# A change to a kernel

A Trainium2 kernel in Tile. Each change is traced through the code before it is run; then its result is given, and at the end why.

## The inputs

From the reference program:

~~~python
kernel_name = 'mk_conv_attn_hybrid_d2_conv_nchw96_99bd79'
~~~

The reference program's inputs, by name, type and shape:

~~~text
x: float32 [32, 96, 56, 56]
L0_conv_w1: float32 [576, 96]
L0_conv_g1: float32 [576]
L0_conv_b1: float32 [576]
L0_conv_m1: float32 [576]
L0_conv_v1: float32 [576]
L0_conv_wdw: float32 [576, 1, 3, 3]
L0_conv_gdw: float32 [576]
L0_conv_bdw: float32 [576]
L0_conv_mdw: float32 [576]
L0_conv_vdw: float32 [576]
L0_conv_w2: float32 [96, 576]
L0_conv_g2: float32 [96]
L0_conv_b2: float32 [96]
L0_conv_m2: float32 [96]
L0_conv_v2: float32 [96]
L1_attn_w1: float32 [192, 96]
L1_attn_bn1_gamma: float32 [192]
L1_attn_bn1_beta: float32 [192]
L1_attn_bn1_mean: float32 [192]
L1_attn_bn1_var: float32 [192]
L1_attn_r: float32 [192, 192]
L1_attn_i: float32 [192, 192]
L1_attn_rb: float32 [192]
L1_attn_ib: float32 [192]
L1_attn_w2: float32 [96, 192]
L1_attn_bn2_gamma: float32 [96]
L1_attn_bn2_beta: float32 [96]
L1_attn_bn2_mean: float32 [96]
L1_attn_bn2_var: float32 [96]
L1_ffn_W1: float32 [384, 96]
L1_ffn_b1: float32 [384]
L1_ffn_W2: float32 [96, 384]
L1_ffn_b2: float32 [96]
~~~

## The kernel

This version passes the check below. Parts that the changes do not touch are left out, as marked.

~~~python
import heapq
from contextlib import ExitStack
import numpy as np
import concourse.bass as bass
import concourse.tile as tile
from concourse import mybir
from concourse.masks import make_identity
from concourse._compat import with_exitstack
F32 = mybir.dt.float32
F16 = mybir.dt.float16
BF16 = mybir.dt.bfloat16
F8 = mybir.dt.float8e5
# ... lines 13 to 16 left out
C = 96
HD = 576
S = 56
NT = S * S
HA = 192
HF = 384
SK = 2 * S
NP = S // 2
R = 28
XR = R + 1
W = R * S
XW = XR * S
NK = 4
G = 7
RP = R // 2
EPS = 1e-5
KD = SK + 2
TAPS = [(0, 0)] + [(a, b) for a in (-1, 0, 1) for b in (-1, 0, 1) if (a, b) != (0, 0)]
def dft_constants():
# ... lines 36 to 43 left out
    wa = np.zeros((2, S, 2, 2, NP))
    for b in range(2):
        wa[b, :, b] = a1
    wb = np.zeros((2, S, NP, 2, S))
# ... lines 48 to 59 left out
    wb = wb.reshape(2, NP, 2, NP, 2, S).transpose(0, 2, 1, 3, 4, 5)
    q = t * S * np.outer(n, n)
    wc = np.zeros((2, S, 2, S))
    wc[0, :, 0], wc[1, :, 0] = np.cos(q), -np.sin(q)
    wc[0, :, 1], wc[1, :, 1] = np.sin(q), np.cos(q)
    ws = np.zeros((2, S, 2, S))
    ws[0, :NP, 0], ws[1, :NP, 0] = np.cos(p0).T, -np.sin(p0).T
    ws[1, 0, 0] = sign
# ... lines 68 to 97 left out
        self.take, self.give, self.late = take, give, late
        self.rank, self.at = rank, at
        self.left = len(after)
        self.next = []
        for a in after:
            a.next.append(self)
class Plan:
    LATE = {"PE": 0.23, "ACT": 0.18, "DVE": 0.15}
# ... lines 106 to 111 left out
    def step(self, engine, cost, emit, after=(), take=(), give=(), late=None, rank=None):
        late = self.LATE.get(engine, 0.1) if late is None else late
        if rank is None:
            rank = self.now
            self.now += self.pace
        s = Step(engine, cost, emit, list(after), list(take), list(give), late, rank, len(self.steps))
        self.steps.append(s)
        return s
    def emit(self):
        ready = {s.engine: [] for s in self.steps}
        idle = dict.fromkeys(ready, True)
        for s in self.steps:
            if not s.left:
                heapq.heappush(ready[s.engine], (s.rank, s.at, s))
        events, count, left = [(0.0, 0, None, None)], 1, len(self.steps)
        while events:
            now = events[0][0]
            while events and events[0][0] <= now:
                _, _, engine, s = heapq.heappop(events)
                if engine:
                    idle[engine] = True
                elif s:
                    for b in s.give:
                        self.free[b] += 1
                    for n in s.next:
                        n.left -= 1
                        if not n.left:
                            heapq.heappush(ready[n.engine], (n.rank, n.at, n))
            for engine, heap in ready.items():
# ... lines 141 to 143 left out
                while heap:
                    item = heapq.heappop(heap)
                    s = item[2]
                    short = {b for b in s.take if self.free[b] < s.take.count(b)}
                    if short or wanted.intersection(s.take):
                        wanted |= short
                        passed.append(item)
# ... lines 151 to 156 left out
                    heapq.heappush(events, (now + s.cost, count, engine, None))
                    heapq.heappush(events, (now + s.cost + s.late, count + 1, None, s))
                    count += 2
# ... lines 160 to 164 left out
def tile_kernel(ctx: ExitStack, tc: tile.TileContext, d: dict, out: bass.AP):
    nc = tc.nc
    nimg = d["x"].shape[0]
    x = d["x"].rearrange("i c a b -> i c (a b)")
    const = ctx.enter_context(tc.tile_pool(name="const", bufs=1))
    psa = ctx.enter_context(tc.tile_pool(name="psa", bufs=3, space=PSUM))
    psw = ctx.enter_context(tc.tile_pool(name="psw", bufs=1, space=PSUM))
    dram = ctx.enter_context(tc.tile_pool(name="scratch", bufs=2, space=DRAM))
    def psum():
        return psa.tile([128, 2, 512], F32, name="ps", tag="ps")
    def slots(ps):
        return ps.rearrange("p j (q w) -> p (j q) w", w=128)
    def cst(shape, name, dt=F32):
        return const.tile(shape, dt, name=name, tag=name)
    def newton(o, s, v, tmp):
        nc.vector.reciprocal(o, s)
# ... lines 181 to 227 stand in the diff
    b2q = cst([C, 1], "b2q")
    band = cst([128, 2, 3, 128], "band")
    gd = cst([KD, G, C], "gd")
# ... lines 231 to 309 stand in the diff
            nc.tensor.matmul(
                ps[0:1, 0, 0:C],
                lhsT=prb[0 : 128 - 64 * j, j : j + 1],
                rhs=w2a[0 : 128 - 64 * j, j, :],
# ... lines 314 to 352 stand in the diff
    HALVES = ((0, 4), (4, G))
    plan = Plan(
        {
            "ps": 3, "pw": 1, "hs": 3, "acc": 7, "product": 3, "hl0": 1, "hl1": 1, "al": 2,
            "xt": 1, "norma": 2, "brief": 3, "xnT": 1, "z": 2, "ya": 1, "wb": 1, "yb": 2,
            "V": 2, "eo": 3, "real": 1, "wd": 1, "gd": 1, "tt": 2, "normf": 2, "u8": 1, "uT": 1,
            "h8": 1, "h16": 2, "y16": 1, "ydr": 4, "gdr": 3, "tdr": 4,
        }
    )
    step = plan.step
    def pe(n, m, passes):
        return passes * max(0.838 * n, 0.872 * m) / 1000
    def act(n, columns=0, source=0.05):
        return source + 0.835 * n / 1000 + 0.093 * columns
    def dve(n, fixed=0.13):
# ... lines 368 to 373 stand in the diff
        def load():
            xs[img, s] = xs_ring[n % 3]
            at = base[s] * S
            nc.sync.dma_start(out=xs[img, s][0:C, :], in_=x[img, :, at : at + XW])
        after = []
        if n >= 3:
            i, t = divmod(n - 3, 2)
            after = [read[i, t], strips[i, t, "hl"]]
        loaded[img, s] = step("SP", 0.1, load, after, late=dma(C * XW), rank=16 * n - 24)
    def unit(img, s, k):
        n = (2 * img + s) * NK + k
# ... lines 385 to 387 left out
        def weight(dr, dc):
            at = 3 * (dr + 1) + dc + 1
            return wdw[:, k, at : at + 1]
        def expand(h):
            def mm():
                if h == 0:
                    u["hs"] = w2.tile([128, XR, S], F32, name="hs", bufs=3)
                u[h] = psum()
                for j in range(2):
                    at = (2 * h + j) * QW
                    nc.tensor.matmul(
                        u[h][:, j, 0:QW],
                        lhsT=w1T[:, 128 * k : 128 * (k + 1)],
                        rhs=xs[img, s][0:C, at : at + QW],
# ... lines 402 to 404 left out
            def evict():
                flat = u["hs"].rearrange("p r c -> p (r c)")
                nc.scalar.activation(
# ... lines 408 to 410 left out
                    bias=b1[:, k : k + 1],
                )
            after = [loaded[img, s]] if h == 0 else [u["first"]]
            e = u["first"] = step("PE", pe(QW, 128, 4), mm, after, ["ps"] + ["hs"] * (h == 0), rank=4 * n + OFF[0] + h)
            return step("ACT", act(2 * QW, 1), evict, [e], [], ["ps"], rank=4 * n + OFF[0] + h)
        e = [expand(0), expand(1)]
        def begin():
            acc[img, s, k] = w1.tile([128, R, S], F32, name="acc", bufs=7)
            nc.scalar.activation(
# ... lines 420 to 422 left out
                scale=weight(up, 0),
                bias=bd[:, k : k + 1],
            )
        def span(dr, dc):
            return max(0, -(o + dr)), min(R, XR - o - dr), max(0, -dc), S - max(0, dc)
        def product(dr):
            def f():
                ra, rb, _, _ = span(dr, 0)
                u["p", dr] = w1.tile([128, R, S], F32, name="product", bufs=3)
                nc.scalar.activation(
                    u["p", dr][:, ra:rb, :], u["hs"][:, ra + o + dr : rb + o + dr, :], AF.Copy, scale=weight(dr, 0)
                )
            return f
        def tap(dr, dc):
            def f():
                ra, rb, ca, cb = span(dr, dc)
                src = u["hs"][:, ra + o + dr : rb + o + dr, ca + dc : cb + dc]
                dst = acc[img, s, k][:, ra:rb, ca:cb]
                nc.vector.scalar_tensor_tensor(dst, src, weight(dr, dc), dst, ALU.mult, ALU.add)
            return f
        def add(to, dr):
            def f():
                ra, rb, _, _ = span(dr, 0)
                t = acc[img, s, k] if to is None else u["p", to]
                nc.gpsimd.dma_start(
                    out=t[:, ra:rb, :].rearrange("p r c -> p (r c)"),
                    in_=u["p", dr][:, ra:rb, :].rearrange("p r c -> p (r c)"),
                    accum_op=ALU.add,
                )
# ... lines 452 to 456 left out
        rest = [q for q in TAPS[1:] if q != (up, 0)]
# ... lines 458 to 460 left out
        for at, q in enumerate(rest):
# ... lines 462 to 466 left out
        ready[img, s, k] = step("ACT", act(W, 0, 0.09), finish, [t], rank=4 * n + OFF[3])
    def last_channels(img, s):
        plan.job(32 * img + 16 * s + START["last"], PACE["last"])
        u = {}
        H = hl[s]
        row = R * s - base[s]
        whole = slice(1 - s, RP + 1 - s)
        def expand():
            xv = xs[img, s].rearrange("p (r c) -> p r c", c=S)
            u["e"] = psum()
            def mm(i, j, at, n):
                a = row + at
                nc.tensor.matmul(
                    u["e"][64 * i : 64 * i + 64, j, (0 if n == 7 else 392) : (392 if n == 7 else 448)],
                    lhsT=w1T[:, NK * 128 :],
# ... lines 482 to 490 left out
            else:
                mm(0, 1, 2 * RP - 1, 1)
        def evict():
            bias = b1[:, NK : NK + 1]
            nc.scalar.activation(
                H[:, whole, :].rearrange("p (j r) c -> p j (r c)", j=2), u["e"][:, :, 0:392], AF.Relu, bias=bias
            )
            at = slice(64 - 64 * s, 128 - 64 * s)
            nc.scalar.activation(
                H[at, RP * s, :], u["e"][at, s, 392:448], AF.Relu, bias=bias[at, :]
            )
        e = step("PE", pe(392, 128, 4) + 0.12, expand, [loaded[img, s]], ["ps", f"hl{s}"])
        strips[img, s, "hl"] = e
        a = step("ACT", act(784, 1) + act(S, 1), evict, [e], [], ["ps"])
        def strip(o, j):
            def f():
                if o == j == 0:
                    acc[img, s, NK] = w1.tile([128, RP, S], F32, name="al", bufs=2)
                    u["d"] = psum()
                pv = u["d"][:, o, 0 : 7 * S].rearrange("p (r c) -> p r c", c=S)
                for dc in (0, -1, 1):
                    ca, cb = max(0, -dc), S - max(0, dc)
                    for t in range(2):
                        at, q = 64 * t, 7 * t + j
                        nc.tensor.matmul(
                            pv[at : at + 64, :, ca:cb],
                            lhsT=band[:, j, dc + 1, 64 * o : 64 * o + 64],
                            rhs=H[:, q : q + 7, ca + dc : cb + dc],
                            start=(j == 0 and dc == 0),
                            stop=(j == 1 and dc == 1),
                            skip_group_check=True,
                        )
            return f
        def finish():
            nc.scalar.activation(
                acc[img, s, NK].rearrange("p (r o) c -> p o r c", o=2),
                u["d"][:, :, 0 : 7 * S].rearrange("p o (r c) -> p o r c", c=S),
                AF.Relu,
                bias=bd[:, NK : NK + 1],
            )
        t = []
# ... lines 532 to 538 stand in the diff
            take = tokens.get("take", []) if n == 0 else []
            give = tokens.get("give", []) if n == len(steps) - 1 else []
            t = [step("DVE", 0.08, f, t, take, give, rank=plan.now)]
            plan.now += CHAIN * plan.pace
        return t
    def norm(u, tag, n, p, after, shift, give):
        stt = nc.vector.scalar_tensor_tensor
        def sums():
            u["st"] = w2.tile([p, n, 6], F32, name=f"st{tag}")
            u["w"], u["sd"], u["d"], u["r"], *m = (
                w2.tile([p, n], F32, name=f"{v}{tag}") for v in ("w", "sd", "d", "r") + ("m",) * shift
# ... lines 550 to 556 left out
        def both(name, at, op):
            return lambda: nc.vector.tensor_tensor(u[name], u["st"][:, :, at], u["st"][:, :, at + 3], op)
        def root():
            nc.scalar.activation(u["sd"], u["w"], AF.Sqrt, scale=1.0 / C)
        t = [step("DVE", 1.12, sums, after, [f"norm{tag}"])]
        if n > G:
            t.append(step("DVE", 1.12, more, t))
        first = [both("d", 1, ALU.subtract), both("w", 2, ALU.add)] + [both("m", 1, ALU.add)] * shift
        t = chain(t, first[:1]) + [s for f in first[1:] for s in chain(t, [f])]
        t = chain(
            t,
            [
                lambda: stt(u["d"], u["d"], C / 4.0, u["d"], ALU.mult, ALU.mult),
                lambda: stt(u["w"], u["d"], C * EPS, u["w"], ALU.add, ALU.add),
# ... lines 571 to 579 left out
        if shift:
            last.append(lambda: stt(u["m"], u["m"], -0.5, u["r"], ALU.mult, ALU.mult))
        return chain(t, last, give=give)
    sent, turns = {}, {}
    def front(img, s):
# ... lines 585 to 587 left out
        def conv(i):
            def f():
                if i == 0:
                    if s == 0:
                        ydr[img] = dram.tile([NP, SK, HA], F32, name="ydr", bufs=4)
                        tdr[img] = dram.tile([2, SK, RP * C], F32, name="tdr", bufs=4)
                    u["t"] = w1.tile([SK, RP, C], F32, name="xt")
                def add(n, t, src, rhs, rows=slice(None), **k):
                    nc.tensor.matmul(
                        u["pw"][0:SK, t, n % 4, 0:C],
                        lhsT=src[rows, (G * t + n) * SK : (G * t + n + 1) * SK],
# ... lines 599 to 602 left out
                if i % 4 == 0:
                    u["pw"] = psw.tile([128, 2, 4, 128], F32, name="pw", tag="pw")
                    n = min(4, G - i)
                    for t in range(2):
                        for m in range(i, i + n):
                            src = xs[img, s][:, x0 : x0 + W]
                            add(m, t, src, ident[0:C, 0:C], start=(m == i), stop=False, is_transpose=True)
                        nc.tensor.matmul(
                            u["pw"][0:SK, t, 0:n, 0:C],
                            lhsT=ones,
                            rhs=shb[:, 0:n, :],
# ... lines 614 to 617 left out
                for t in range(2):
                    for k in range(NK):
                        src = acc[img, s, k].rearrange("p r c -> p (r c)")
                        add(i, t, src, w2T[:, k, :], start=False, stop=False)
                if i in (3, 6):
                    last = acc[img, s, NK].rearrange("p r c -> p (r c)")
                    for n in range(i - i % 4, i + 1):
                        for t in range(2):
                            rows = slice(64 * t, 64 * t + 64)
                            nc.tensor.matmul(
                                u["pw"][0:SK, t, n % 4, 0:C],
                                lhsT=last[rows, n * SK : (n + 1) * SK],
                                rhs=w2T[rows, NK, :],
                                start=False,
                                stop=True,
                                skip_group_check=True,
                            )
            return f
        def evict(a, b):
            def f():
                nc.scalar.activation(
                    u["t"].rearrange("p (t i) c -> p t i c", t=2)[:, :, a:b, :],
                    u["pw"][0:SK, :, 0 : b - a, 0:C],
                    AF.Copy,
                )
# ... lines 643 to 649 stand in the diff
            cost = pe(C, SK, 16) + n * (pe(C, SK, 2) + 0.08)
            if i in (3, 6):
                cost += pe(C, SK, 2 * (i % 4 + 1))
            t = [
                step(
                    "PE",
                    cost,
                    conv(i),
                    t,
                    ["pw"] * (i % 4 == 0) + ["xt"] * (i == 0) + ["ydr", "tdr"] * (s == 0 and i == 0),
# ... lines 660 to 662 left out
            if i in (3, 6):
                a = i - i % 4
                ev.append(step("ACT", act((i + 1 - a) * 2 * C), evict(a, i + 1), t, [], ["pw"]))
        read[img, s] = t[0]
        sent[img, s] = step("SP", 0.1, keep, ev, late=dma(2 * SK * G * C) + 1)
        t = norm(u, "a", RP, SK, ev, False, [])
        for j in range(2):
            mixer_in(img, s, j, u, t)
    def mixer_in(img, s, j, v, after):
        h = 2 * s + j
        u = {}
        def scale():
# ... lines 675 to 681 stand in the diff
            for q in range(G):
                nc.tensor.transpose(pv[0:C, q, 0:SK], u["xn"][:, q, :], ident[0:SK, 0:SK])
        def turned():
            nc.scalar.activation(
                xnT[0:C, :].rearrange("p (q w) -> p q w", w=SK), slots(u["ps"])[0:C, 0:G, 0:SK], AF.Copy
            )
        t = step("PE", pe(SK, C, G), turn, [t], ["ps", "xnT"], ["brief"])
        t = step("ACT", act(G * SK), turned, [t], [], ["ps"])
        def project(i, a, b):
            def f():
                u["p", i] = psum()
                u["z", i] = w2.tile([SK, 4, HA], F32, name="z")
                pv = u["p", i].rearrange("p j (q w) -> p (j q) w", w=256)
                for q in range(a, b):
                    nc.tensor.matmul(
                        pv[0:SK, q - a, 0:HA],
                        lhsT=xnT[:, q * SK : (q + 1) * SK],
                        rhs=watt,
                        start=True,
                        stop=True,
                    )
            return f
        def bend(i, a, b):
            def f():
                pv = u["p", i].rearrange("p j (q w) -> p (j q) w", w=256)
                nc.scalar.activation(u["z", i][:, 0 : b - a, :], pv[0:SK, 0 : b - a, 0:HA], AF.Relu)
            return f
        def spread(i, a, b):
            def f():
                if i == 0:
                    u["ya"] = w1.tile([SK, G, HA], F32, name="ya")
                u["y", i] = psum()
                for j, q in enumerate(range(0, b - a, 2)):
                    e = min(q + 2, b - a)
                    nc.tensor.matmul(
                        u["y", i][0:SK, j, 0 : (e - q) * HA], lhsT=wa, rhs=u["z", i][:, q:e, :], start=True, stop=True
                    )
            return f
        def gather(i, a, b):
            def f():
                ps, ya = u["y", i], u["ya"]
                pv = ps[0:SK, :, 0 : 2 * HA].rearrange("p j (q h) -> p j q h", h=HA)
                if b - a == 4:
                    nc.scalar.activation(
                        ya[:, a:b, :].rearrange("p (j q) h -> p j (q h)", j=2), ps[0:SK, :, 0 : 2 * HA], AF.Copy
                    )
                else:
                    nc.scalar.activation(ya[:, a : a + 2, :], pv[:, 0, :, :], AF.Copy)
                    nc.scalar.activation(ya[:, a + 2 : b, :], pv[:, 1, 0 : b - a - 2, :], AF.Copy)
            return f
        ends = []
        for i, (a, b) in enumerate(HALVES):
            n = b - a
            p = step("PE", pe(HA, SK, 2 * n), project(i, a, b), [t], ["ps", "z"], ["xnT"] * i)
            p = step("ACT", act(n * HA), bend(i, a, b), [p], [], ["ps"])
            p = step("PE", pe(HA, SK, 2 * n), spread(i, a, b), [p] + ends, ["ps"] + ["ya"] * (i == 0), ["z"])
            ends = ends + [step("ACT", act(n * HA, 0, 0.05 + 0.05 * i), gather(i, a, b), [p], [], ["ps"])]
        def send():
            yv = ydr[img].rearrange("g (ri b p) h -> ri b g (p h)", ri=2, b=2)
            for b in range(2):
                for ri in range(2):
                    at = b * S + ri * NP
                    nc.sync.dma_start(
                        out=yv[ri, b, :, h * G * HA : (h + 1) * G * HA],
                        in_=u["ya"][at : at + NP, :, :].rearrange("p q h -> p (q h)"),
                    )
        sent[img, "y", h] = step("SP", 0.3, send, ends, [], ["ya"], late=dma(SK * G * HA))
    def mid(img, half):
        g0 = 2 * G * half
        plan.job(32 * img + START["mid"] + 16 * half, PACE["mid"])
        u = {}
        def matrix():
            u["wb"] = w1.tile([SK, 2 * G, SK], F32, name="wb")
            nc.sync.dma_start(
                out=u["wb"].rearrange("p k m -> p (k m)"), in_=d["wb"][:, g0 * SK : (g0 + 2 * G) * SK]
            )
        def load(t):
            def f():
                u["yb", t] = w2.tile([SK, G, HA], F32, name="yb")
                nc.sync.dma_start(
# ... lines 762 to 768 stand in the diff
            for t in range(2)
        ]
        def spread(part):
            def f():
                u["V", part] = w2.tile([128, G, 2, S], F32, name="V")
                u["eo", part] = w1.tile([128, G, 2, S], F32, name="eo", bufs=3)
                u["X", part] = psum()
                pv = slots(u["X", part])
                for q in range(G):
                    for s in range(2) if part == 2 else (part,):
                        if part == 2:
                            o, lhsT = pv[64 * s : 64 * s + 64, q, 0:SK], u["yb", s][:, q, 128:HA]
                        else:
                            o, lhsT = pv[:, q, 0:SK], u["yb", s][:, q, 0:128]
                        nc.tensor.matmul(o, lhsT=lhsT, rhs=u["wb"][:, G * s + q, :], start=True, stop=True)
            return f
        real = half == 0
        def weigh(part):
            def f():
                j = part // 2
                rd, im, rb, ib = (cw[:, j, n : n + 1] for n in range(4))
                V = u["V", part]
                Xv = slots(u["X", part])[:, 0:G, 0:SK].rearrange("p q (r w) -> p q r w", r=2)
                nc.scalar.activation(V[:, :, 0, :], Xv[:, :, 1, :], AF.Identity, scale=im, bias=rb)
                nc.scalar.activation(V[:, :, 1, :], Xv[:, :, 0, :], AF.Identity, scale=im, bias=ib)
                if real and part != 1:
                    u["real", part] = w1.tile([128, 2], F32, name=f"real{j}")
                    nc.scalar.activation(u["real", part], Xv[:, 0, :, 0], AF.Relu, scale=rd, bias=rb)
            return f
        def combine(part, op):
            def f():
                rd = cw[:, part // 2, 0:1]
                X = slots(u["X", part])[:, 0:G, 0:SK]
                V = u["V", part].rearrange("p q r w -> p q (r w)")
                to = V
                if op == ALU.subtract:
                    to = u["b", part] = w1.tile([128, G, SK], F32, name="sb", tag="brief", bufs=3)
                nc.vector.scalar_tensor_tensor(to, X, rd, V, ALU.mult, op)
            return f
        def bend(part):
            def f():
                nc.scalar.activation(u["V", part], u["V", part], AF.Relu)
            return f
        def fold(part):
            def f():
                j = part // 2
                a, e = u["V", part], u["eo", part]
                b = u["b", part].rearrange("p q (r w) -> p q r w", r=2)
                nc.vector.scalar_tensor_tensor(
                    e[:, :, 0, :], b[:, :, 0, :], m2rb[:, j : j + 1], a[:, :, 0, :], ALU.max, ALU.add
                )
                nc.vector.scalar_tensor_tensor(
                    e[:, :, 1, :], b[:, :, 1, :], 0.0, a[:, :, 1, :], ALU.min, ALU.add
                )
            return f
        def place(part):
            def f():
                n = 64 if part == 2 else 128
                nc.vector.tensor_copy(u["eo", part][0:n, 0, :, 0], u["real", part][0:n, :])
            return f
        folds = []
        for part in (0, 2, 1):
            r = real and part != 1
            need = [w] + (yb if part == 2 else [yb[part]])
# ... lines 833 to 861 left out
            def f():
                for q in range(G):
                    nc.tensor.matmul(
                        slots(u["P", t])[0:SK, q, 0:C],
                        lhsT=u["eo", t][:, q, :, :].rearrange("p r w -> p (r w)"),
                        rhs=w2a[:, 0, :],
                        start=False,
                        stop=True,
                        skip_group_check=True,
                    )
            return f
        def projected(t):
            def f():
                u["p", t] = w1.tile([SK, G * C], F32, name="pj", tag="brief", bufs=3)
                nc.scalar.activation(
                    u["p", t].rearrange("p (q c) -> p q c", c=C), slots(u["P", t])[0:SK, 0:G, 0:C], AF.Copy
                )
# ... lines 879 to 881 left out
            def f():
                p = u["p", t]
                ps = u["I", t] = psum()
                if half == 0 and t == 0:
                    nc.tensor.matmul(ps[0:SK, 0, 0:C], lhsT=ws, rhs=p[:, 0:C], start=True, stop=True)
                    nc.tensor.matmul(ps[0:SK, 0, C:n], lhsT=wc, rhs=p[:, C:n], start=True, stop=True)
                else:
                    nc.tensor.matmul(ps[0:SK, 0, 0:n], lhsT=wc, rhs=p[:, 0:n], start=True, stop=True)
                nc.tensor.matmul(ps[0:SK, 1, 0:n], lhsT=wc, rhs=p[:, n:], start=True, stop=True)
            return f
        def inverted(t):
            def f():
                if (img, "g") not in sent:
                    gdr[img] = dram.tile([NP, SK, C], F32, name="gdr", bufs=3)
                    sent[img, "g"] = True
                u["g", t] = w1.tile([SK, G * C], F32, name="gc", tag="brief", bufs=3)
                nc.scalar.activation(
                    u["g", t].rearrange("p (j w) -> p j w", j=2), u["I", t][0:SK, :, 0:n], AF.Copy
                )
            return f
        def send(t):
            def f():
                gv = gdr[img].rearrange("p (b ri g) c -> ri (p b) (g c)", b=2, ri=2)
                at = (g0 + G * t) * C
                for ri in range(2):
                    nc.sync.dma_start(out=gv[ri, :, at : at + G * C], in_=u["g", t][S * ri : S * (ri + 1), :])
# ... lines 908 to 918 left out
    def back(img, h):
# ... lines 920 to 925 left out
        def load():
            nc.sync.dma_start(
                out=gd[0:SK, :, :], in_=gdr[img][G * h : G * (h + 1)].rearrange("q p c -> p q c")
            )
# ... lines 930 to 932 left out
        after = [sent[img, "g", half, t] for half in range(2) for t in range(2)]
        loads = [
# ... lines 935 to 952 left out
        def quantize(a, b):
            def f():
                if a == 0:
                    u["u8"] = w1.tile([SK, G, C], F8, name="u8")
                for q in range(a, b):
                    nc.scalar.activation(
                        u["u8"][:, q, :],
                        u["t"][:, q, :],
                        AF.Identity,
                        scale=u["r"][:, q : q + 1],
                        bias=u["m"][:, q : q + 1],
                        saturate=False,
                    )
# ... lines 966 to 973 left out
        def turned():
            u["uT"] = w1.tile([C, G * SK], F8, name="uT")
            nc.scalar.activation(
# ... lines 977 to 979 left out
                saturate=False,
# ... lines 981 to 984 left out
            def f():
                if c == 0:
                    u["h8"] = w1.tile([128, 3, G * SK], F8, name="h8")
                u["h", c] = w2.tile([128, G * SK], F16, name="h16")
                u["H", c] = psum()
                for j in range(2):
                    nc.tensor.matmul(
                        u["H", c][:, j, 0:n],
                        lhsT=w1q[:, 128 * c : 128 * (c + 1)],
                        rhs=u["uT"][:, n * j : n * (j + 1)],
                        start=True,
                        stop=True,
                    )
            return f
        def copied(c):
            def f():
                nc.scalar.activation(u["h", c].rearrange("p (j w) -> p j w", j=2), u["H", c][:, :, 0:n], AF.Copy)
            return f
        def bend(c):
            def f():
                nc.vector.tensor_scalar(u["h", c], u["h", c], b1q[:, c : c + 1], 0.0, ALU.add, ALU.max)
            return f
        def quantized(c):
            def f():
                nc.scalar.activation(u["h8"][:, c, :], u["h", c], AF.Copy, saturate=False)
# ... lines 1010 to 1077 left out
def layouts(i):
# ... lines 1079 to 1084 left out
    bn = [hidden(i[p + n]) for n in ("g1", "b1", "m1", "v1", "gdw", "bdw", "mdw", "vdw")]
    cols = [i[p + n] for n in ("g2", "b2", "m2", "v2")]
    cols += [i[a + n] for n in ("bn2_gamma", "bn2_beta", "bn2_mean", "bn2_var")] + [i[f + "b2"]]
    wdw = np.asarray(i[p + "wdw"])[:, 0].swapaxes(1, 2).reshape(HD, 9)
    given = {
# ... lines 1090 to 1113 left out
def kernel(**inputs):
# ... lines 1115 to 1117 left out
    given = layouts(inputs)
# ... lines 1119 to 1130 left out
~~~

## The check

Each version is built for the chip and then run in the instruction-level simulator with its race detector on. The run must end, and the outputs must be finite and agree with the reference within bounds. A version can fail by a data race, a semaphore race, a deadlock, NaN or inf, wrong values, a read of memory that it has not written, or a refusal by the build. The simulator fills memory that was never written with NaN and refuses most reads of bytes that still belong to an earlier tile. Tile gives a tile its slot at its first write; tiles of one tag take their slots in the order in which the code first writes them, while other ready work may be reordered; a deadlock over slots is found when the kernel is built.

## Change 1, to the kernel above

~~~diff
--- before.py
+++ after.py
@@ -181,47 +181,25 @@
         nc.vector.tensor_mul(tmp, o, o)
         nc.vector.scalar_tensor_tensor(tmp, tmp, -0.5, v, ALU.mult, ALU.mult)
         nc.vector.scalar_tensor_tensor(o, tmp, 1.5, o, ALU.add, ALU.mult)
+    w2 = ctx.enter_context(tc.tile_pool(name="w2", bufs=2))
+    w1 = ctx.enter_context(tc.tile_pool(name="w1", bufs=1))
     ident = cst([128, 128], "ident")
-    make_identity(nc, ident)
     ident16 = cst([C, C], "ident16", F16)
-    nc.vector.tensor_copy(ident16, ident[0:C, 0:C])
     ident8 = cst([SK, SK], "ident8", F8)
-    nc.vector.tensor_copy(ident8, ident[0:SK, 0:SK], saturate=False)
-    def load(shape, name, src, dt=F32):
-        t = cst(shape, name, dt)
-        nc.sync.dma_start(out=t, in_=src)
-        return t
-    w1T = load([C, HD], "w1T", d["w1T"])
+    w1T = cst([C, HD], "w1T")
     w2T = cst([128, NK + 1, C], "w2T")
-    nc.sync.dma_start(
-        out=w2T[:, 0:NK, :], in_=d["w2T"][0 : NK * 128, :].rearrange("(k p) c -> p k c", p=128)
-    )
-    for s in range(2):
-        nc.sync.dma_start(out=w2T[64 * s : 64 * s + 64, NK, :], in_=d["w2T"][NK * 128 :, :])
-    wdw = load([128, NK + 1, 9], "wdw", d["wdw"])
+    wdw = cst([128, NK + 1, 9], "wdw")
     watt = cst([C + 1, HA], "watt")
-    nc.sync.dma_start(out=watt[0:C, :], in_=d["a_w1T"])
     w2a = cst([128, 2, C], "w2a")
-    nc.sync.dma_start(out=w2a[:, 0, :], in_=d["a_w2T"][0:128, :])
-    for s in range(2):
-        nc.sync.dma_start(out=w2a[64 * s : 64 * s + 64, 1, :], in_=d["a_w2T"][128:, :])
     cw = cst([128, 2, 4], "cw")
-    for n, v in enumerate((d["rd"], d["id"], d["bias"][0], d["bias"][1])):
-        v = v.rearrange("(p o) -> p o", o=1)
-        nc.sync.dma_start(out=cw[:, 0, n : n + 1], in_=v[0:128])
-        for s in range(2):
-            nc.sync.dma_start(out=cw[64 * s : 64 * s + 64, 1, n : n + 1], in_=v[128:])
-    wa = load([SK, SK], "wa", d["wa"])
-    wc = load([SK, SK], "wc", d["wc"])
-    ws = load([SK, SK], "ws", d["ws"])
+    wa = cst([SK, SK], "wa")
+    wc = cst([SK, SK], "wc")
+    ws = cst([SK, SK], "ws")
     b1 = cst([128, NK + 1], "b1")
     bd = cst([128, NK + 1], "bd")
     m2rb = cst([128, 2], "m2rb")
-    eps = cst([128, 1], "eps")
-    nc.vector.memset(eps, EPS)
     shb = cst([3, 4, C], "shb", BF16)
     ones = cst([3, SK], "ones", BF16)
-    nc.vector.memset(ones, 1.0)
     w1q = cst([C, HF], "w1q", F8)
     w2q = cst([128, 3, C], "w2q", F8)
     b1q = cst([128, 3], "b1q")
@@ -231,79 +209,136 @@
     xnT = cst([C + 1, G * SK], "xnT")
     xs_ring = [cst([C, XW], f"xs{j}") for j in range(3)]
     hl = [cst([128, RP + 1, S], f"hl{s}") for s in range(2)]
-    nc.vector.memset(hl[0][0:64, 0, :], 0.0)
-    nc.vector.memset(hl[1][64:128, RP, :], 0.0)
+    scratch = [w1.tile([128, G * SK], F32, name="eo", bufs=3) for _ in range(3)]
+    scratch += [w2.tile([128, G * SK], F32, name="V") for _ in range(2)]
+    scratch.append(w1.tile([SK, 2 * G * SK], F32, name="wb"))
+    scratch += [w2.tile([SK, G * HA], F32, name="yb") for _ in range(2)]
+    used = [0] * len(scratch)
+    def tmp(p, n, dt=F32):
+        words = n if dt == F32 else n // 2
+        t = next(j for j, v in reversed([*enumerate(scratch)]) if v.shape[0] >= p and used[j] + words <= v.shape[1])
+        v = scratch[t][0:p, used[t] : used[t] + words]
+        used[t] += words
+        return v if dt == F32 else v.bitcast(dt)
+    def load(queue, o, src):
+        queue.dma_start(out=o, in_=src)
+        return o
+    def row(queue, name, n, p):
+        return load(queue, tmp(p, n), d[name].partition_broadcast(p))
+    def column(queue, at):
+        with nc.allow_non_contiguous_dma(reason="96 numbers"):
+            return load(queue, tmp(1, C), d["cols"][:, at : at + 1].rearrange("c o -> o c"))
+    vec = load(nc.sync, tmp(128, 8 * (NK + 1)), d["bn"].rearrange("p v k -> p (v k)"))
+    vec = vec.rearrange("p (v k) -> p v k", v=8)
+    load(nc.sync, w1T, d["w1T"])
+    load(nc.sync, wdw, d["wdw"])
+    make_identity(nc, ident)
     nc.gpsimd.memset(xnT[C : C + 1, :], 1.0)
-    with tc.tile_pool(name="setup", bufs=1) as sp:
-        def row(name, n, p):
-            t = sp.tile([p, n], F32, name=f"row_{name}")
-            nc.sync.dma_start(out=t, in_=d[name].partition_broadcast(p))
-            return t
-        def column(at):
-            t = sp.tile([1, C], F32, name=f"col_{at}")
-            with nc.allow_non_contiguous_dma(reason="96 numbers"):
-                nc.sync.dma_start(out=t, in_=d["cols"][:, at : at + 1].rearrange("c o -> o c"))
-            return t
-        def scale_of(g, v, shape, name):
-            s = sp.tile(shape, F32, name=f"s_{name}")
-            tmp = sp.tile(shape, F32, name=f"t_{name}")
-            q = sp.tile(shape, F32, name=f"q_{name}")
-            nc.vector.tensor_scalar_add(v, v, EPS)
-            nc.scalar.activation(q, v, AF.Sqrt)
-            newton(s, q, v, tmp)
-            nc.vector.tensor_mul(s, s, g)
-            return s
-        def shift_of(o, b, m, s, shape, name):
-            tmp = sp.tile(shape, F32, name=f"h_{name}")
-            nc.vector.tensor_mul(tmp, m, s)
-            nc.vector.tensor_sub(o, b, tmp)
-        vec = sp.tile([128, 8, NK + 1], F32, name="vec")
-        nc.sync.dma_start(out=vec, in_=d["bn"])
-        shape = [128, NK + 1]
-        s = scale_of(vec[:, 4, :], vec[:, 7, :], shape, "d")
-        shift_of(bd, vec[:, 5, :], vec[:, 6, :], s, shape, "d")
-        nc.vector.tensor_mul(wdw, wdw, s.unsqueeze(2).to_broadcast([128, NK + 1, 9]))
-        s = scale_of(vec[:, 0, :], vec[:, 3, :], shape, "1")
-        shift_of(b1, vec[:, 1, :], vec[:, 2, :], s, shape, "1")
-        ps = psum()
-        for k in range(NK + 1):
-            j, at = divmod(128 * k, 512)
-            nc.tensor.matmul(
-                ps[0:C, j, at : at + 128],
-                lhsT=s[:, k : k + 1].to_broadcast([128, C]),
-                rhs=ident,
-                start=True,
-                stop=True,
-            )
-        nc.vector.tensor_mul(w1T[:, 0:512], w1T[:, 0:512], ps[0:C, 0, :])
-        nc.vector.tensor_mul(w1T[:, 512:HD], w1T[:, 512:HD], ps[0:C, 1, 0 : HD - 512])
-        s = scale_of(row("g2", C, 128), row("v2", C, 128), [128, C], "w2")
-        sh = sp.tile([1, C], F32, name="sh2")
-        shift_of(sh, column(1), column(2), s[0:1, :], [1, C], "w2")
+    nc.gpsimd.memset(band, 0.0)
+    nc.gpsimd.memset(hl[0][0:64, 0, :], 0.0)
+    nc.gpsimd.memset(hl[1][64:128, RP, :], 0.0)
+    nc.gpsimd.memset(ones, 1.0)
+    def loads():
+        q = nc.sync
+        yield row(q, "g2", C, 128), row(q, "v2", C, 128), column(q, 1), column(q, 2)
+        load(q, w2T[:, 0:NK, :], d["w2T"][0 : NK * 128, :].rearrange("(k p) c -> p k c", p=128))
+        for s in range(2):
+            load(q, w2T[64 * s : 64 * s + 64, NK, :], d["w2T"][NK * 128 :, :])
+        load(q, watt[0:C, :], d["a_w1T"])
+        yield [row(q, n, HA, C + 1) for n in ("a_g1", "a_v1", "a_b1", "a_m1")]
+        load(q, wa, d["wa"])
+        load(q, w2a[:, 0, :], d["a_w2T"][0:128, :])
+        for s in range(2):
+            load(q, w2a[64 * s : 64 * s + 64, 1, :], d["a_w2T"][128:, :])
+        for n, v in enumerate((d["rd"], d["id"], d["bias"][0], d["bias"][1])):
+            v = v.rearrange("(p o) -> p o", o=1)
+            load(q, cw[:, 0, n : n + 1], v[0:128])
+            for s in range(2):
+                load(q, cw[64 * s : 64 * s + 64, 1, n : n + 1], v[128:])
+        yield row(q, "a_g2", C, 128), row(q, "a_v2", C, 128), column(q, 5), column(q, 6)
+        load(q, wc, d["wc"])
+        load(q, ws, d["ws"])
+        f2 = tmp(128, 3 * C).rearrange("p (k c) -> p k c", k=3)
+        yield (
+            load(q, tmp(C, HF), d["f_W1T"]),
+            load(q, f2, d["f_W2T"].rearrange("(k p) c -> p k c", p=128)),
+            load(q, tmp(128, 3), d["f_b1"]),
+            load(q, tmp(C, 1), d["cols"][:, 8:9]),
+        )
+    given = []
+    loads = loads()
+    def fetch():
+        given.append(next(loads))
+    def scale_of(g, v, p, n):
+        s, r, w = tmp(p, n), tmp(p, n), tmp(p, n)
+        nc.vector.tensor_scalar_add(v, v, EPS)
+        nc.scalar.activation(r, v, AF.Sqrt)
+        newton(s, r, v, w)
+        nc.vector.tensor_mul(s, s, g)
+        return s
+    def shift_of(o, b, m, s, w):
+        nc.vector.tensor_mul(w, m, s)
+        nc.vector.tensor_sub(o, b, w)
+    s = scale_of(vec[:, 0, :], vec[:, 3, :], 128, NK + 1)
+    ps = psum()
+    for k in range(NK + 1):
+        j, at = divmod(128 * k, 512)
+        nc.tensor.matmul(
+            ps[0:C, j, at : at + 128],
+            lhsT=s[:, k : k + 1].to_broadcast([128, C]),
+            rhs=ident,
+            start=True,
+            stop=True,
+        )
+    shift_of(b1, vec[:, 1, :], vec[:, 2, :], s, tmp(128, NK + 1))
+    nc.vector.tensor_mul(w1T[:, 0:512], w1T[:, 0:512], ps[0:C, 0, :])
+    nc.vector.tensor_mul(w1T[:, 512:HD], w1T[:, 512:HD], ps[0:C, 1, 0 : HD - 512])
+    s = scale_of(vec[:, 4, :], vec[:, 7, :], 128, NK + 1)
+    shift_of(bd, vec[:, 5, :], vec[:, 6, :], s, tmp(128, NK + 1))
+    nc.vector.tensor_mul(wdw, wdw, s.unsqueeze(2).to_broadcast([128, NK + 1, 9]))
+    def bands(j):
+        def f():
+            for dc in range(3):
+                for i in range(2):
+                    for o in range(2):
+                        dr = 2 * j - 1 + i - o
+                        if abs(dr) <= 1:
+                            at, to = slice(64 * i, 64 * i + 64), slice(64 * o, 64 * o + 64)
+                            k = 3 * (dr + 1) + dc
+                            nc.vector.tensor_scalar_mul(band[at, j, dc, to], ident[at, at], wdw[at, NK, k : k + 1])
+        return f
+    def second():
+        g, v, b, m = given[0]
+        s = scale_of(g, v, 128, C)
+        sh, rest = tmp(1, C), tmp(1, C)
+        shift_of(sh, b, m, s[0:1, :], rest)
         for n in range(3):
-            part = sp.tile([1, 4, C], BF16, name=f"part{n}")
-            nc.vector.tensor_copy(part, sh.unsqueeze(1).to_broadcast([1, 4, C]))
-            nc.sync.dma_start(out=shb[n : n + 1, :, :], in_=part)
-            rest = sp.tile([1, C], F32, name=f"rest{n}")
-            nc.vector.tensor_sub(rest, sh, part[:, 0, :])
+            part = tmp(1, 4 * C, BF16)
+            nc.vector.tensor_copy(part.rearrange("p (q c) -> p q c", q=4), sh.unsqueeze(1).to_broadcast([1, 4, C]))
+            nc.scalar.dma_start(out=shb[n : n + 1, :, :].rearrange("p q c -> p (q c)"), in_=part)
+            nc.vector.tensor_sub(rest, sh, part[:, 0:C])
             sh = rest
         nc.vector.tensor_mul(w2T, w2T, s.unsqueeze(1).to_broadcast([128, NK + 1, C]))
-        s = scale_of(row("a_g2", C, 128), row("a_v2", C, 128), [128, C], "w2a")
-        sh = sp.tile([1, C], F32, name="sh2a")
-        shift_of(sh, column(5), column(6), s[0:1, :], [1, C], "w2a")
-        nc.vector.tensor_mul(w2a, w2a, s.unsqueeze(1).to_broadcast([128, 2, C]))
-        s1 = scale_of(row("a_g1", HA, C + 1), row("a_v1", HA, C + 1), [C + 1, HA], "watt")
+    def attention():
+        g, v, b, m = given[1]
+        s1 = scale_of(g, v, C + 1, HA)
         nc.vector.tensor_mul(watt[0:C, :], watt[0:C, :], s1[0:C, :])
-        mean = sp.tile([C, C], F32, name="mean")
+        mean = tmp(C, C)
         nc.vector.memset(mean, 1.0 / C)
         ps = psum()
         nc.tensor.matmul(ps[0:C, 0, 0:HA], lhsT=mean, rhs=watt[0:C, :], start=True, stop=True)
         nc.vector.tensor_sub(watt[0:C, :], watt[0:C, :], ps[0:C, 0, 0:HA])
-        sh1 = sp.tile([C + 1, HA], F32, name="sh1")
-        shift_of(sh1, row("a_b1", HA, C + 1), row("a_m1", HA, C + 1), s1, [C + 1, HA], "watt")
+        sh1 = tmp(C + 1, HA)
+        shift_of(sh1, b, m, s1, v)
         nc.vector.tensor_copy(watt[C : C + 1, :], sh1[C : C + 1, :])
+    def mixer():
+        g, v, b, m = given[2]
+        s = scale_of(g, v, 128, C)
+        sh = tmp(1, C)
+        shift_of(sh, b, m, s[0:1, :], tmp(1, C))
+        nc.vector.tensor_mul(w2a, w2a, s.unsqueeze(1).to_broadcast([128, 2, C]))
         nc.vector.tensor_scalar_mul(m2rb, cw[:, :, 2], -2.0)
-        prb = sp.tile([128, 2], F32, name="prb")
+        prb = tmp(128, 2)
         nc.vector.tensor_scalar_mul(prb, cw[:, :, 2], 2.0)
         ps = psum()
         for j in range(2):
@@ -314,39 +349,20 @@
                 start=(j == 0),
                 stop=(j == 1),
             )
-        ge = sp.tile([1, C], F32, name="ge")
-        nc.vector.tensor_copy(ge, ps[0:1, 0, 0:C])
-        for q in range(G):
-            nc.sync.dma_start(out=gd[SK : SK + 1, q, :], in_=sh)
-            nc.sync.dma_start(out=gd[SK + 1 : SK + 2, q, :], in_=ge)
-        nc.gpsimd.memset(band, 0.0)
-        for j in range(2):
-            for dc in range(3):
-                for i in range(2):
-                    for o in range(2):
-                        dr = 2 * j - 1 + i - o
-                        if abs(dr) <= 1:
-                            at, to = slice(64 * i, 64 * i + 64), slice(64 * o, 64 * o + 64)
-                            k = 3 * (dr + 1) + dc
-                            nc.vector.tensor_scalar_mul(band[at, j, dc, to], ident[at, at], wdw[at, NK, k : k + 1])
-        f1 = sp.tile([C, HF], F32, name="f1")
-        nc.sync.dma_start(out=f1, in_=d["f_W1T"])
+        for n, v in enumerate((sh, ps[0:1, 0, 0:C])):
+            rows = tmp(1, G * C)
+            nc.vector.tensor_copy(rows.rearrange("p (q c) -> p q c", q=G), v.unsqueeze(1).to_broadcast([1, G, C]))
+            nc.scalar.dma_start(out=gd[SK + n : SK + n + 1, :, :].rearrange("p q c -> p (q c)"), in_=rows)
+    def ffn():
+        f1, f2, fb, fc = given[3]
+        nc.vector.tensor_copy(ident16, ident[0:C, 0:C])
+        nc.vector.tensor_copy(ident8, ident[0:SK, 0:SK], saturate=False)
         nc.vector.tensor_copy(w1q, f1, saturate=False)
-        f2 = sp.tile([128, 3, C], F32, name="f2")
-        nc.sync.dma_start(out=f2, in_=d["f_W2T"].rearrange("(k p) c -> p k c", p=128))
         nc.vector.tensor_copy(w2q, f2, saturate=False)
-        fb = sp.tile([128, 3], F32, name="fb")
-        nc.sync.dma_start(out=fb, in_=d["f_b1"])
-        fb8 = sp.tile([128, 3], F8, name="fb8")
-        nc.vector.tensor_copy(fb8, fb, saturate=False)
-        nc.vector.tensor_copy(b1q, fb8)
-        fc = sp.tile([C, 1], F32, name="fc")
-        nc.sync.dma_start(out=fc, in_=d["cols"][:, 8:9])
-        fc8 = sp.tile([C, 1], F8, name="fc8")
-        nc.vector.tensor_copy(fc8, fc, saturate=False)
-        nc.vector.tensor_copy(b2q, fc8)
-    w2 = ctx.enter_context(tc.tile_pool(name="w2", bufs=2))
-    w1 = ctx.enter_context(tc.tile_pool(name="w1", bufs=1))
+        for o, v, p, n in ((b1q, fb, 128, 3), (b2q, fc, C, 1)):
+            v8 = tmp(p, 8, F8)[:, 0:n]
+            nc.vector.tensor_copy(v8, v, saturate=False)
+            nc.vector.tensor_copy(o, v8)
     xs, acc, ydr, gdr, tdr = {}, {}, {}, {}, {}
     base = [0, R - 1]
     QW = XW // 4
@@ -368,6 +384,12 @@
         return fixed + n / 960
     def dma(n):
         return 2.2 + n * 4 / 200e3
+    bands_set = [step("DVE", 1.2, bands(j), rank=2.0 + j) for j in range(2)]
+    sets = []
+    for n, (f, count) in enumerate(((second, 4), (attention, 9), (mixer, 19), (ffn, 8))):
+        t = step("SP", 0.55 * count, fetch, sets[-1:], late=4.0, rank=-20.0 + n)
+        sets.append(step("DVE", 3.0, f, sets[-1:] + [t], rank=14.0 + 4 * n))
+    second_set, mixer_set, *mid_set = sets
     loaded, ready, strips, read = {}, {}, {}, {}
     def load_half(img, s):
         n = 2 * img + s
@@ -532,7 +554,7 @@
         for o in range(2):
             for j in range(2):
                 first = ["ps", "al"] if o == j == 0 else []
-                t = [step("PE", pe(7 * S, 128, 6), strip(o, j), [a] + t, first, [f"hl{s}"] * (o * j))]
+                t = [step("PE", pe(7 * S, 128, 6), strip(o, j), [a] + t + bands_set, first, [f"hl{s}"] * (o * j))]
         strips[img, s] = step("ACT", act(14 * S, 1), finish, t, [], ["ps"])
     def chain(t, steps, **tokens):
         for n, f in enumerate(steps):
@@ -643,7 +665,7 @@
             return f
         def keep():
             nc.sync.dma_start(out=tdr[img][s], in_=u["t"].rearrange("p q c -> p (q c)"))
-        t = [ready[img, s, k] for k in range(NK)] + [strips[img, s]]
+        t = [ready[img, s, k] for k in range(NK)] + [strips[img, s], second_set]
         ev = []
         for i in range(G):
             n = min(4, G - i) if i % 4 == 0 else 0
@@ -675,7 +697,7 @@
             at = slice(G * j, G * j + G)
             u["xn"] = w1.tile([SK, G, C], F32, name="xn", tag="brief", bufs=3)
             nc.vector.tensor_mul(u["xn"], v["t"][:, at, :], v["r"][:, at].unsqueeze(2).to_broadcast([SK, G, C]))
-        t = step("DVE", dve(G * C, 0.06), scale, after + [sent[img, s]] * j, ["brief"], ["norma", "xt"] * j)
+        t = step("DVE", dve(G * C, 0.06), scale, after + [sent[img, s]] * j + [mixer_set], ["brief"], ["norma", "xt"] * j)
         def turn():
             u["ps"] = psum()
             pv = slots(u["ps"])
@@ -762,7 +784,7 @@
                     out=u["yb", t], in_=ydr[img][g0 + G * t : g0 + G * (t + 1)].rearrange("g p h -> p g h")
                 )
             return f
-        after = [sent[img, "y", h] for h in range(4)]
+        after = [sent[img, "y", h] for h in range(4)] + mid_set
         w = step("SP", 0.1, matrix, after[:1], ["wb"], late=dma(2 * G * SK * SK))
         yb = [
             step("SP", 0.1, load(t), after, ["yb"], ["ydr"] * (half and t), late=dma(SK * G * HA))
~~~

### Trace

1. Diff, hunk by hunk.
   - Hunk 1 opens pools `w2` and `w1` early. Constants become bare `cst` tiles, and `eps` goes.
   - Hunk 2 replaces the `setup` pool with eight scratch tiles under tags `eo`, `V`, `wb`, `yb`, carved by `tmp`. DMAs move into the generator `loads`; arithmetic moves into `bands`, `second`, `attention`, `mixer`, `ffn`. The `hl` and `ones` memsets move to GpSimd.
   - Hunk 3 rewrites the `gd` rows and the fp8 constants.
   - Hunk 4 adds `bands_set` and four pairs of SP and DVE steps.
   - Hunks 5 to 8 add `bands_set`, `second_set`, `mixer_set` and `mid_set` as prerequisites of strips, conv, scale and mid.

2. Scratch capacity. Does `next(...)` in `tmp` run dry? The scratch sizes in words are 784 five times (128 partitions), 1568 once and 1344 twice (112 partitions).
   - 128 partitions, tile 4: `vec` 40, then 15+5 and 15+5, gives 80. Rows g2 and v2 give 272, and `second`'s three make 560. Rows a_g2 and a_v2 make 752, `prb` 754, `f_b1` 757, and the v8 tile takes 4 more.
   - `mixer`'s 288 go to tile 3, and `f2` brings that to 576.
   - 112 partitions, tile 7: two columns 192, `sh` and `rest` 384, three bf16 parts of 192 words make 960, two 192-word rows fill 1344.
   - Tile 6: two rows 384, three of 192 make 960, `mean` 1056, `sh1` 1248, one column 1344.
   - Tile 5: a column, `sh` and a temporary give 288, a 672-word row 960. The second 672-word row does not fit there (1632), nor in tile 4 or tile 3 (288+672=960), so it takes tile 2. `f1` brings tile 5 to 1344.

   Everything fits. Tiles 0 and 1 are never touched.

3. Scratch against the later tiles of the same tags. Can a real `wb`, `yb`, `V` or `eo` be written while setup still needs its slot? `after = [...] + mid_set` gates the loads of `mid`. The matrix step takes only `after[:1]`, so `wb` is gated by `sent[img, "y", 0]`, not by `mid_set`. That output needs `mixer_set`. Could `matrix` therefore be emitted before `ffn` reads `f1` in scratch tile 5? With `bufs=1`, the new `wb` would then need a slot whose last reader is traced later. This turns on ranks and costs: the fetch chain has ranks -20 to -17 and DVE ranks 14 to 26, while `mid` sits behind `START["mid"]`, which is left out. It stays a possible hazard, not a shown one.

4. Unpacking. `second_set, mixer_set, *mid_set = sets` has `sets` in the order second, attention, mixer, ffn. So `mixer_set` is the attention step and `mid_set` is [mixer, ffn]. The scale step in `mixer_in` waits for attention, which finishes `watt`. `mid` needs `w2a`, `cw`, `m2rb`, `gd`, `wc` and `ws`; its `yb` loads wait for both remaining sets. The names are odd but the gates serve those readers.

5. Which DMAs does each call of `fetch` issue? `next(loads)` runs the generator up to and including the evaluation of the next `yield` expression; lines after that `yield` run only at the following call.
   - Call 0: rows g2 and v2, columns 1 and 2. It stops at `yield row(q, "g2", C, 128), ... column(q, 2)`. Four DMAs, matching `(second, 4)`.
   - Call 1: `load(q, w2T[:, 0:NK, :], ...)`, two tails of `w2T`, `watt`, then four a_ rows.
   - Call 2: `wa`, `w2a`, `cw`, then rows and columns of the third set.
   - Call 3: `wc`, `ws`, and the ffn tensors.

   Counts 8, 20 and 6 differ from 9, 19 and 8, but those numbers only multiply a modelled cost.

6. Does every setup function find its operands fetched? The loop is:
   `t = step("SP", 0.55 * count, fetch, sets[-1:], ...)`
   `sets.append(step("DVE", 3.0, f, sets[-1:] + [t], ...))`
   - n=0: `sets[-1:]` is empty, so fetch 0 has no prerequisite; `second` follows fetch 0.
   - n=1: fetch 1 has `second` as prerequisite; `attention` follows both.
   - n=2: fetch 2 follows `attention`; n=3: fetch 3 follows `mixer`.

   `attention` uses `given[1]` and `watt`, both from call 1. `mixer` uses `given[2]`, `w2a` and `cw`, from call 2. `ffn` uses `given[3]`, from call 3. `second` uses `given[0]`, from call 0, and also ends with `nc.vector.tensor_mul(w2T, w2T, s.unsqueeze(1)...)`.

7. Who has written `w2T` when `second` is traced? Hunk 1 keeps only `w2T = cst([128, NK + 1, C], "w2T")`, an allocation. The only DMAs into it are in call 1. Call 1 is a step whose `after` is `second`, and `emit` pushes a step only when `n.left` reaches 0, after the earlier step's completion event. So no rank can put fetch 1 before `second`. In program order the multiply is the first access, and it both reads and writes `w2T`. Dependencies follow traced accesses, so the later DMA is a write after that write, not its producer. The read covers 128 by 5 by 96 words of a constant tile that nothing filled: all NaN in the simulator. Afterwards the DMA overwrites the product with unscaled weights, so the g2 scale would be lost even were the read let through.

8. Similar check on `wa`. It is loaded in call 2, while `spread` in `mixer_in` is gated only by attention. Fetch 2 becomes ready when attention ends; SP rank -18 puts it ahead of other SP work then. The scale, turn, turned, project and bend steps lie in between, so `wa` is likely traced first, though no edge forces it.

9. Operands of the other new instructions. `nc.vector.tensor_copy(..., v.unsqueeze(1)...)` with `v = ps[0:1, 0, 0:C]` is a VectorE read of PSUM, which the Trainium skill allows. The `nc.gpsimd.memset` calls target SBUF only. The `gd` rows go out by `nc.scalar.dma_start` from SBUF, same dtype on both sides. `ident` and `band` are written before `bands` and the first matmuls in code order. These close.

10. Weighing. The certain fault is step 7: `second` multiplies `w2T` before any load into it has been issued, on every schedule the plan can produce. The `wb` question of step 3 and `wa` of step 8 are only possible. Lost scaling and NaN are consequences of the same access. The forecast is a failure by reading memory that was never written, met early in the run.

Verdict before the run: it reads memory that it has not written, or goes out of bounds (chance of passing: 4 in 100).

### Result

The version read memory that it had not written, or went out of bounds.

~~~text
RuntimeError: Attempt to read data for sbuf tensor w2T_76 (id: 10) accessed memory that's uninitialized
~~~

## Trying a fix

Step 7 found it: the message's `w2T_76` is the constant `w2T`, multiplied by `second` before call 1 of `fetch` loads it. Its three loads must precede the first `yield`. The same slip threatens `wa` (step 8), so its load goes before the second `yield`, which gates `attention`.

~~~diff
--- before.py
+++ after.py
@@ -241,11 +241,11 @@
     def loads():
         q = nc.sync
-        yield row(q, "g2", C, 128), row(q, "v2", C, 128), column(q, 1), column(q, 2)
         load(q, w2T[:, 0:NK, :], d["w2T"][0 : NK * 128, :].rearrange("(k p) c -> p k c", p=128))
         for s in range(2):
             load(q, w2T[64 * s : 64 * s + 64, NK, :], d["w2T"][NK * 128 :, :])
+        yield row(q, "g2", C, 128), row(q, "v2", C, 128), column(q, 1), column(q, 2)
         load(q, watt[0:C, :], d["a_w1T"])
+        load(q, wa, d["wa"])
         yield [row(q, n, HA, C + 1) for n in ("a_g1", "a_v1", "a_b1", "a_m1")]
-        load(q, wa, d["wa"])
         load(q, w2a[:, 0, :], d["a_w2T"][0:128, :])
         for s in range(2):
~~~

Call 0 now issues seven DMAs, and `w2T` is filled before `second` scales it; `attention` follows the load of `wa`, so `spread` does too. No `tmp` call moves, so the scratch totals stand. Left are the `wb` slot, whose matrix step does not wait for `ffn`, and any fault hidden by the first; the left-out ranks likely keep `wb` late enough. Chance of passing: 84 in 100.

The patched version passed the check.

The pass confirms that loading `w2T` before `second` cures the fault; the patched version was not run on a chip. The batching by `fetch` stays. "must precede" is too strong: the multiply could instead move into a later gated step. The move of `wa` was not tested alone, and that `wb` comes late enough guesses at left-out ranks. `matrix` could also wait for `mid_set`. The modelled counts 4, 9 and 8 stay, where the calls issue 7, 6 and 6.

## Why change 1 failed

The rule comes from the code: `next(loads)` issues only what stands up to the `yield` it reaches, and `Plan.emit` starts a step only once its prerequisites have finished. For an operand that a call loads, the plan therefore guarantees that the load is traced first only if the consumer waits for that call.

Before the change the DMAs into `w2T` followed its `cst` line, well before the multiply.

A chip would compute wrong values too: the multiply works on leftover bytes and the later traced DMA puts unscaled weights into `w2T`. A conv step traced after that DMA lacks the `g2` scale, and one traced before it uses the product of the leftover bytes (not run).

The trace in hindsight. The forecast was right. Step 7 decided it, resting on the `yield` boundary of step 5 and the edge of step 6. The DMA counts 4, 8, 20 and 6 and the scratch totals of step 2 recount correctly.

Step 1 is false where it says of hunk 2 that "arithmetic moves into `bands`, `second`, `attention`, `mixer`, `ffn`": `ffn` is defined in hunk 3, and `mixer` is completed there. It is also too broad: the loads of `vec`, `w1T` and `wdw` and the arithmetic for `b1`, `bd`, `w1T` and `wdw` stay outside `loads` and those functions. Step 4 lists `gd` among what `mid` needs, but no printed line of `mid` uses it; `back` loads `gd[0:SK, :, :]`.

Step 3 rested on the left-out `START["mid"]`. The patched version keeps that `wb` gate and passed. Step 8's ordering of `wa` was a likelihood without an edge; the patched version issues `wa` in call 1, ahead of `attention`, so it lacks that gap.

To carry over. When one-off loads move into a generator pumped by scheduled steps, list what each `next` really issues: lines below a `yield` belong to the following call. Then check that every consumer's step follows the calls that load its operands, in-place ones included.
